# A change to a kernel

A Trainium2 kernel in raw Bass. Each change is traced through the code before it is run; then its result is given, and at the end why.

## The inputs

From the reference program:

~~~python
kernel_name = 'mk_seq_preln_d1_jaxref_r4_332231'
_drawn_inputs = setup_inputs
def setup_inputs(seed: int=0):
    np.random.seed(seed)
    _w = jnp.asarray
    def _L0_attn_setup():
        import jax, jax.numpy as jnp
        import numpy as np
        B, S, QD = (2, 1024, 512)
        H, D = (32, 64)
        INNER = H * D
        key = jax.random.key(seed)
        ks = jax.random.split(key, 6)
        scale = 1.0 / np.sqrt(QD)
        return {'hidden_states': jax.random.normal(ks[0], (B, S, QD), dtype=jnp.float32), 'Wq': jax.random.normal(ks[1], (QD, INNER), dtype=jnp.float32) * scale, 'Wk': jax.random.normal(ks[2], (QD, INNER), dtype=jnp.float32) * scale, 'Wv': jax.random.normal(ks[3], (QD, INNER), dtype=jnp.float32) * scale, 'Wo': jax.random.normal(ks[4], (INNER, QD), dtype=jnp.float32) * (1.0 / np.sqrt(INNER)), 'bo': jax.random.normal(ks[5], (QD,), dtype=jnp.float32) * 0.01}
    _L0_attn_in = _L0_attn_setup()
    def _L0_ffn_setup():
        import jax, jax.numpy as jnp
        import numpy as np
        E, TOP_K, D, H = (8, 2, 512, 352)
        B, S = (2, 512)
        key = jax.random.key(seed)
        ks = jax.random.split(key, 8)
        x = jax.random.normal(ks[0], (B, S, D), dtype=jnp.float32)
        gate_w = jax.random.normal(ks[1], (E, D), dtype=jnp.float32) * (1.0 / np.sqrt(D))
        gate_b = jax.random.normal(ks[2], (E,), dtype=jnp.float32) * 0.01
        bias = jnp.zeros((E,), dtype=jnp.float32)
        w1 = jax.random.normal(ks[3], (E, H, D), dtype=jnp.float32) * (1.0 / np.sqrt(D))
        b1 = jax.random.normal(ks[4], (E, H), dtype=jnp.float32) * 0.01
        w2 = jax.random.normal(ks[5], (E, D, H), dtype=jnp.float32) * (1.0 / np.sqrt(H))
        b2 = jax.random.normal(ks[6], (E, D), dtype=jnp.float32) * 0.01
        return {'x': x, 'gate_w': gate_w, 'gate_b': gate_b, 'bias': bias, 'w1': w1, 'b1': b1, 'w2': w2, 'b2': b2}
    _L0_ffn_in = _L0_ffn_setup()
    _d = {'L0_attn_hidden_states': _L0_attn_in['hidden_states'], 'L0_attn_Wq': _L0_attn_in['Wq'], 'L0_attn_Wk': _L0_attn_in['Wk'], 'L0_attn_Wv': _L0_attn_in['Wv'], 'L0_attn_Wo': _L0_attn_in['Wo'], 'L0_attn_bo': _L0_attn_in['bo'], 'L0_ffn_gate_w': _L0_ffn_in['gate_w'], 'L0_ffn_gate_b': _L0_ffn_in['gate_b'], 'L0_ffn_bias': _L0_ffn_in['bias'], 'L0_ffn_w1': _L0_ffn_in['w1'], 'L0_ffn_b1': _L0_ffn_in['b1'], 'L0_ffn_w2': _L0_ffn_in['w2'], 'L0_ffn_b2': _L0_ffn_in['b2']}
    _x0 = _d['L0_attn_hidden_states']
    _d['L0_attn_hidden_states'] = jax.random.normal(jax.random.fold_in(jax.random.key(seed), 1), (1, 2048, 512), dtype=_x0.dtype)
    del _x0
    return _d
def setup_inputs(seed=0):
    import zlib
    import numpy as np
    out = dict(_drawn_inputs(seed))
    spreads = {'L0_ffn_bias': (0.0, 0.1)}
    factors = {'L0_ffn_b1': 8.0, 'L0_ffn_b2': 8.0}
    for name, (base, spread) in spreads.items():
        noise = np.random.default_rng([zlib.crc32(name.encode()), seed]).standard_normal(out[name].shape)
        drawn = base * np.exp(spread * noise) if base else spread * noise
        out[name] = jnp.asarray(drawn.astype(out[name].dtype))
    for name, factor in factors.items():
        out[name] = (out[name] * factor).astype(out[name].dtype)
    return out
~~~

## The kernel

This version passes the check below. Parts that the changes do not touch are left out, as marked.

~~~python
from contextlib import ExitStack
import concourse.bass as bass
from concourse import mybir
F32 = mybir.dt.float32
F32R = mybir.dt.float32r
BF16 = mybir.dt.bfloat16
F16 = mybir.dt.float16
I32 = mybir.dt.int32
U32 = mybir.dt.uint32
ALU = mybir.AluOpType
ACT = mybir.ActivationFunctionType
AX_X = mybir.AxisListType.X
ds = bass.ds
P = 128
T = 2048
D = 512
INNER = 2048
HD = 64
NT = T // P
FB = D // P
CW = 512
NC = INNER // CW
# ... lines 23 to 27 left out
EH = E * H
HB = 3
HR = H - 2 * P
W1T = EH // P
NS = T * 2 // P + E - 1
TW = NS + 1
EROWS = T // P + 1
# ... lines 35 to 37 left out
KB = 1024
BASE = 16512
def block_kernel(nc, x, Wq, Wk, Wv, Wo, bo, gate_w, gate_b, gbias, w1, b1, w2, b2, out):
    xnT_dram = nc.dram_tensor("xnT_dram", (NT, P, D), F32, kind="Internal").ap()
    xn2_dram = nc.dram_tensor("xn2_dram", (T + P, D), F32, kind="Internal").ap()
    meta_dram = nc.dram_tensor("meta_dram", (MROWS * P, 2), F32, kind="Internal").ap()
    meta_rows = meta_dram.rearrange("(r p) v -> r (p v)", p=P)
    def sb(name, cols, at, dt=F32, parts=P):
        assert at + (2 if dt in (BF16, F16) else 4) * cols <= 229344 - BASE, name
        return nc.alloc_sbuf_tensor_at(name, [parts, cols], dt, offset=BASE + at)
# ... lines 48 to 75 left out
    wq_hi = [sb(f"wq_hi{c}", FB * CW, WQ_HI[c] * KB, F32R) for c in range(NC)]
    wq_lo = [sb(f"wq_lo{c}", FB * CW, WQ_LO[c] * KB, F32R) for c in range(NC)]
# ... lines 78 to 82 left out
    x_in = sb("x_in", D, 170 * KB)
# ... lines 84 to 87 left out
    gw_b = sb("gw_b", 5 * D, 180 * KB)
    gw_late = sb("gw_late", 3 * D, 190 * KB)
    M0 = 200 * KB
    ident = sb("ident", P, M0)
    ones = sb("ones", P, M0 + 512, F32R)
    neg_ident = sb("neg_ident", P, M0 + 512, F32R)
    bd_hi = sb("bd_hi", P, M0 + 1024, F32R)
    bd_lo = sb("bd_lo", P, M0 + 2048, F32R)
    bo_b = sb("bo_b", D, M0 + 3072)
    scores = sb("scores", E, M0 + 5120)
    top8 = sb("top8", E, M0 + 5152)
    topi8 = sb("topi8", E, M0 + 5184, U32)
    gb_b = sb("gb_b", E, M0 + 5760)
    gb2_b = sb("gb2_b", E, M0 + 5792)
    b1_in = sb("b1_in", H, 172 * KB, parts=E)
    gw_in = sb("gw_in", D, 174 * KB, parts=E)
    gwT = sb("gwT", FB * E, M0 + 5216)
    nrec = sb("nrec", 2 * HC, M0 + 5344)
    scores_pe = sb("scores_pe", E, M0 + 5408)
    xn2T = sb("xn2T", D, 201 * KB)
    b2_in = sb("b2_in", P, 174 * KB - 512, parts=FB * E)
    eps = sb("eps", 1, M0 + 5824)
    warm = sb("warm", 1, M0 + 5632)
    st6 = sb("st6", 6, M0 + 5856)
    mv = sb("mv", 2, M0 + 5888)
    rs = sb("rs", 5, M0 + 5920)
    nrm = sb("nrm", 3 * HC, M0 + 5952)
    top = sb("top", NT * E, M0 + 6048)
    topi = sb("topi", NT * E, M0 + 6560, U32)
    slot_token = sb("slot_token", TW, M0 + 7072, I32)
    slot_gate = sb("slot_gate", TW, M0 + 7232)
    tile_expert = sb("tile_expert", TW, M0 + 7392, I32)
    b1T = sb("b1T", HB * E, M0 + 7552)
    b2T = sb("b2T", FB * E, M0 + 7712)
    zero = sb("zero", D, 198 * KB)
    w1_hi = sb("w1_hi", FB * EH, 0, F32R)
    w1_lo = sb("w1_lo", FB * EH, 44 * KB, F32R)
    w2_hi = sb("w2_hi", E * HB * D, 88 * KB, F32R)
    w2_lo = sb("w2_lo", E * HB * D, 136 * KB, F32R)
# ... lines 127 to 133 stand in the diff
    meta_in = sb("meta_in", 2 * P, M0 + 3072)
    R2 = 196 * KB
    used = [R2]
    def small_sb(name, cols, dt=F32):
        at_ = used[0]
        used[0] += -(-(2 if dt is BF16 else 4) * cols // 32) * 32
        assert used[0] <= R2 + 4 * KB
        return sb(name, cols, at_, dt)
    iota_e = small_sb("iota_e", E)
    iota_j = small_sb("iota_j", TW)
    k128 = small_sb("k128", NT)
    tri8 = small_sb("tri8", E * E)
    iota_p = small_sb("iota_p", 1)
    ebase = small_sb("ebase", E)
    idp = small_sb("idp", NT)
    before = small_sb("before", P, BF16)
    ones_b = small_sb("ones_b", P, BF16)
    cum = [small_sb(f"cum{b}", E, BF16) for b in range(2)]
    mask = [small_sb(f"mask{b}", E, BF16) for b in range(2)]
    hot = [small_sb(f"hot{b}", 2 * E) for b in range(2)]
    idx2 = [small_sb(f"idx2{b}", 2) for b in range(2)]
    slot8 = [small_sb(f"slot8{b}", E) for b in range(2)]
    prod = small_sb("prod", 2 * E)
    slot_i = [small_sb(f"slot_i{b}", 2, I32) for b in range(2)]
    vals = [small_sb(f"vals{b}", 4) for b in range(2)]
    iota32 = sb("iota32", P, used[0], I32)
# ... lines 160 to 170 stand in the diff
    near = sb("near", TW, M0 + 6048)
    gate_e = sb("gate_e", TW, M0 + 7840)
    gate_s = sb("gate_s", TW, M0 + 6208)
    gT_hi = sb("gT_hi", D, 184 * KB, F32R)
    gT_lo = sb("gT_lo", D, 186 * KB, F32R)
    h_in = sb("h_in", H, 188 * KB)
    hT = sb("hT", HB * P, 188 * KB + 1408)
    hT_hi = [sb("hT_hi0", HB * P, 190 * KB + 896, F32R), sb("hT_hi1", HB * P, M0 + 5120, F32R)]
# ... lines 179 to 181 left out
    y = sb("y", 2 * D, M0 + 1024)
    with ExitStack() as ctx:
# ... lines 184 to 194 left out
        s_gw = sem("s_gw")
# ... lines 196 to 200 left out
        s_wq = [sem(f"s_wq{i}") for i in range(NC)]
# ... lines 202 to 204 left out
        pool_link = sem("pool_link")
# ... lines 206 to 248 left out
        wq_lo_ready = sem("wq_lo_ready")
# ... lines 250 to 257 left out
        s_xin = sem("s_xin")
        xb_ready = sem("xb_ready")
# ... lines 260 to 265 left out
        xn2T_ready = sem("xn2T_ready")
# ... lines 267 to 270 left out
        r_consts = sem("r_consts")
# ... lines 272 to 274 left out
        s_w1a = sem("s_w1a")
# ... lines 276 to 279 left out
        w_put = sem("w_put")
        w_hi_ready = sem("w_hi_ready")
        w_lo_ready = sem("w_lo_ready")
        neg_ready = sem("neg_ready")
        w_sub_put = sem("w_sub_put")
        w_act_ready = sem("w_act_ready")
        meta_filled = sem("meta_filled")
        s_meta = [sem(f"s_meta{i}") for i in range(2)]
        s_metain = sem("s_metain")
# ... lines 289 to 298 left out
        after_ready = sem("after_ready")
# ... lines 300 to 309 left out
        s_add = [sem(f"s_add{i}") for i in range(2)]
# ... lines 311 to 320 left out
        y_ready = sem("y_ready")
        w1_rows = w1.rearrange("e h d -> (e h) d")
        WSTEPS = W1T + E * HB
        w_bank = lambda k: (pK, pK, pA, pA, pA, pA)[k % 6][:, (0, 1, 0, 1, 2, 3)[k % 6] * 512:((0, 1, 0, 1, 2, 3)[k % 6] + 1) * 512]
        PE_STEPS = [*range(6), 11, 15, 19, 22, 25, 31, 37]
        W1_SUBS = sum(k < W1T for k in PE_STEPS)
        DVE_STEPS = [k for k in range(WSTEPS) if k not in PE_STEPS]
        def w_step(k, w1_to, w2_to, bank):
            if k < W1T:
                return bank.rearrange("p (f n) -> p f n", f=FB), P, \
                    w1_to[:, :].rearrange("p (f n) -> p f n", f=FB)[:, :, k * P:(k + 1) * P]
            e, hb = divmod(k - W1T, HB)
# ... lines 333 to 346 left out
        gw_bank = (pA[:, 0:512], pA[:, 512:1024], gw_late[:, 2 * D:3 * D])
        m_bank = lambda n: pA[:, 0:512] if isinstance(n, int) and n >= NP - 4 else pX[:, :]
        halves = lambda a: a[:, :].rearrange("p (a n) -> p a n", a=2)
        y_bank = lambda i: pA[:, (i - (NS - 2)) * 512:(i - (NS - 3)) * 512] if isinstance(i, int) and i >= NS - 2 else pK[:, 512:1024]
        @block.sync
        def _(sp):
# ... lines 353 to 355 left out
            for g in range(4):
# ... lines 357 to 361 left out
                if g == 0:
                    sp.dma_start(b1_in[:, :], b1).then_inc(s_b, 16)
                    sp.dma_start(b2_in[:, :], b2.rearrange("e (f n) -> (e f) n", n=P)).then_inc(s_b, 16)
                    sp.dma_start(gw_in[:, :], gate_w).then_inc(s_b, 16)
            sp.dma_start(bo_b[:, :], bo.partition_broadcast(P)).then_inc(s_small, 16)
            sp.dma_start(gb_b[:, :], gate_b.partition_broadcast(P)).then_inc(s_small, 16)
            sp.dma_start(gb2_b[:, :], gbias.partition_broadcast(P)).then_inc(s_small, 16)
            for c in range(1, NC):
# ... lines 370 to 380 left out
            sp.wait_ge(wk_lo_ready, NC * FB)
# ... lines 382 to 394 left out
            def next_wq(c):
                sp.wait_ge(wq_hi_ready, 2 * c)
                sp.wait_ge(wq_lo_ready, 2 * c)
# ... lines 398 to 409 left out
            sp.dma_start(x_in[:, :], x[0:P, :]).then_inc(s_xin, 16)
            sp.wait_ge(m_put, NP)
            sp.wait_ge(m_lo_ready, NP)
            sp.wait_ge(meta_src_ready, 1)
            sp.dma_start(meta_rows[0:P, :], meta_src[:, :]).then_inc(meta_filled, 16)
            sp.dma_start(meta_rows[P:MROWS, :], meta_src[0:MROWS - P, :]).then_inc(meta_filled, 16)
            sp.wait_ge(zero_ready, 1)
            sp.dma_start(out[T:T + P, :], zero[:, :]).then_inc(dump_stored, 16)
            sp.dma_start(xn2_dram[T:T + P, :], zero[:, :]).then_inc(dump_stored, 16)
# ... lines 419 to 436 stand in the diff
                sp.dma_start(x_in[:, :], x[ds((t + 1) * P, P), :]).then_inc(s_xin, 16)
                sp.wait_ge(xn2_ready, t)
# ... lines 439 to 444 stand in the diff
                tile_io(t)
            tile_io(NT - 2)
            def load_w2(e):
                sp.dma_start(w2_in[e][:, :].rearrange("p (f n) -> p f n", f=FB)[:, :, 0:H],
                             w2[e].rearrange("(f p) n -> p f n", p=P)).then_inc(s_w2[e], 16)
            sp.wait_ge(q_put, NC * NT - 3)
            load_w1(6, 10, s_w1b)
            sp.wait_ge(q_put, NC * NT - 2)
            load_w1(10, 14, s_w1b)
# ... lines 454 to 457 left out
            sp.wait_ge(q_put, NC * NT - 1)
            load_w1(14, 15, s_w1b)
            sp.wait_ge(q_put, NC * NT)
            load_w1(15, 16, s_w1c)
            load_w2(0)
            load_w2(1)
            sp.wait_ge(dots_done, E * (NT - 2))
            load_w1(17, W1T, s_w1c)
# ... lines 466 to 482 stand in the diff
            sp.wait_ge(s_add[1], 16 * (NS // 2))
            sp.wait_ge(x2_stored, 16 * NT)
            sp.wait_ge(dump_stored, 32)
        @block.gpsimd
        def _(pool):
            pool.memset(ident[:, :], 1.0).then_inc(pool_own, 1)
            pool.wait_ge(pool_own, 1)
            pool.affine_select(ident[:, :], ident[:, :], pattern=[[-1, P]], base=0, channel_multiplier=1,
                               compare_op=ALU.is_equal, fill=0.0).then_inc(ident_ready, 1)
# ... lines 492 to 496 left out
            def link(ins):
                linked[0] += 1
                ins.then_inc(pool_link, 1)
                pool.wait_ge(pool_link, linked[0])
# ... lines 501 to 520 left out
            link(pool.memset(meta_src[:, :], FAR))
            link(pool.iota(iota32[:, :], pattern=[[1, P]], base=T, channel_multiplier=0))
            pool.tensor_copy(meta_src[:, :].rearrange("p (r v) -> p r v", v=2)[:, :, 0], iota32[:, :]).then_inc(meta_src_ready, 1)
# ... lines 524 to 526 left out
            def put_xb(t):
                pool.wait_ge(s_xin, 16 * t + 16)
                if not (isinstance(t, int) and t == 0):
                    pool.wait_ge(x2_ready, t)
                pool.tensor_tensor(xb[:, :], x_in[:, :], bo_b[:, :], ALU.add).then_inc(xb_ready, 1)
            put_xb(0)
            link(pool.iota(iota32[:, 0:E], pattern=[[1, E]], base=0, channel_multiplier=0))
            link(pool.tensor_copy(iota_e[:, :], iota32[:, 0:E]))
            link(pool.iota(iota32[:, 0:TW], pattern=[[1, TW]], base=0, channel_multiplier=0))
            link(pool.tensor_copy(iota_j[:, :], iota32[:, 0:TW]))
            link(pool.iota(iota32[:, 0:NT], pattern=[[P, NT]], base=0, channel_multiplier=0))
            link(pool.tensor_copy(k128[:, :], iota32[:, 0:NT]))
            link(pool.memset(k128[:, 0:1], -1.0))
            link(pool.iota(iota32[:, 0:1], pattern=[[1, 1]], base=0, channel_multiplier=1))
            link(pool.tensor_copy(iota_p[:, :], iota32[:, 0:1]))
            link(pool.iota(iota32[:, 0:NT], pattern=[[P, NT]], base=0, channel_multiplier=1))
            link(pool.tensor_copy(idp[:, :], iota32[:, 0:NT]))
            link(pool.iota(iota32[:, 0:E], pattern=[[EROWS * P, E]], base=0, channel_multiplier=0))
            link(pool.tensor_copy(ebase[:, :], iota32[:, 0:E]))
            link(pool.memset(tri8[:, :], 1.0))
            link(pool.affine_select(tri8[:, :].rearrange("p (a b) -> p a b", a=E), tri8[:, :].rearrange("p (a b) -> p a b", a=E),
                                    pattern=[[1, E], [-1, E]], base=0, channel_multiplier=0,
# ... lines 549 to 559 stand in the diff
            pair2 = lambda a: a[:, :].rearrange("p (c e) -> p c e", c=2)
            over2 = lambda a: a[:, :].unsqueeze(1).to_broadcast([P, 2, E])
            def step(r, i, ins):
                ins.then_inc(route_step, 1)
                pool.wait_ge(route_step, STEPS * r + i)
                pool.nop(nofuse=True)
            def put_mask(r, b, stored):
                pool.wait_ge(top_kept, r + 1)
                pool.nop(nofuse=True)
# ... lines 569 to 571 left out
                pool.tensor_tensor(mask[b][:, :], hot[b][:, 0:E], hot[b][:, E:2 * E], ALU.add).then_inc(mask_ready, 1)
                if stored is not None:
                    pool.wait_ge(s_meta[b], stored)
                    pool.nop(nofuse=True)
# ... lines 576 to 579 left out
            def put_slots(r, b):
                pool.wait_ge(mask_ready, r + 1)
                pool.tensor_tensor(cum[1 - b][:, :], cum[b][:, :], mask[b][:, :], ALU.add).then_inc(cum_ready, 1)
                pool.wait_ge(slot_ready, r + 1)
                step(r, 4, pool.tensor_tensor(pair2(prod), pair2(hot[b]), over2(slot8[b]), ALU.mult))
                step(r, 5, pool.tensor_tensor(pair2(prod)[:, :, 0:4], pair2(prod)[:, :, 0:4], pair2(prod)[:, :, 4:8], ALU.add))
                step(r, 6, pool.tensor_tensor(pair2(prod)[:, :, 0:2], pair2(prod)[:, :, 0:2], pair2(prod)[:, :, 2:4], ALU.add))
                step(r, 7, pool.tensor_tensor(pair2(prod)[:, :, 0:1], pair2(prod)[:, :, 0:1], pair2(prod)[:, :, 1:2], ALU.add))
# ... lines 588 to 605 left out
            def gather(i):
                if i == 0:
                    pool.wait_ge(ids_ready, 1)
                if i >= 2:
                    pool.wait_ge(gT_put, i - 1)
                pool.indirect_dma_start(xg[:, i % 2 * D:(i % 2 + 1) * D], None, xn2_dram,
                                        bass.IndirectOffsetOnAxis(slot_token[:, i:i + 1].bitcast(U32), 0)).then_inc(s_g[i % 2], 16)
# ... lines 613 to 619 stand in the diff
                    pool.nop(nofuse=True)
                elif i >= 2:
# ... lines 622 to 635 stand in the diff
            pool.wait_ge(q_put, NC * NT)
            put_b2(0)
            put_b2(1)
            put_mask(NT - 1, 1, 32 * (NT // 2 - 1))
            put_slots(NT - 1, 1)
            tabled = [0]
            def tab(ins):
                tabled[0] += 1
                ins.then_inc(table_step, 1)
                pool.wait_ge(table_step, tabled[0])
            def fold(a, n):
                while n > 1:
                    n //= 2
                    tab(pool.tensor_tensor(a[:, :, 0:n], a[:, :, 0:n], a[:, :, n:2 * n], ALU.add))
            pool.wait_ge(x2_ready, NT)
            pool.wait_ge(qs_ready, NC * NT)
            pool.wait_ge(o_put, NC * NT)
# ... lines 653 to 660 left out
            tab(pool.tensor_scalar(spare, tiles_of, -1.0, float(EROWS), ALU.mult, ALU.add))
            row8 = small[:, 4 * E:5 * E].unsqueeze(1)
            tab(pool.tensor_tensor(row8, past.unsqueeze(1), spare.unsqueeze(1), ALU.mult))
            fold(row8, E)
            tab(pool.tensor_tensor(row8[:, :, 0:1], row8[:, :, 0:1], iota_p[:, :].unsqueeze(1), ALU.add))
            tab(pool.tensor_scalar(meta_row[:, :].unsqueeze(1), row8[:, :, 0:1], float(MROWS - 1), None, ALU.min))
            for b in range(2):
                pool.wait_ge(s_meta[b], 16 * NT)
            pool.indirect_dma_start(meta_in[:, :], None, meta_rows, bass.IndirectOffsetOnAxis(meta_row[:, :].bitcast(U32), 0)
                                    ).then_inc(s_metain, 16)
# ... lines 671 to 690 stand in the diff
            tab(pool.tensor_scalar(padt[:, 0:NS], padt[:, 0:NS], E - 0.5, None, ALU.is_ge))
            tab(pool.tensor_tensor(same[:, 0:NS - 1], same[:, 0:NS - 1], padt[:, 1:NS], ALU.add))
            tab(pool.tensor_scalar(same[:, :], same[:, :], 1.0, -16.0, ALU.min, ALU.mult))
            tab(pool.tensor_scalar(same2[:, 1:2], same2[:, 0:1], 0.0, None, ALU.is_equal))
            tab(pool.tensor_tensor(same[:, :], same[:, :], add_base[:, :], ALU.add))
            tab(pool.tensor_tensor(same2[:, 0:1], same2[:, 1:2], padt[:, NS - 1:NS], ALU.add))
            tab(pool.tensor_scalar(same2[:, 1:2], same2[:, 0:1], 1.0, -16.0, ALU.min, ALU.mult))
# ... lines 698 to 705 stand in the diff
                    gather(i + 5)
                add_out(i)
        @block.scalar
        def _(act):
            def split_wk(c, b):
                if c == 0:
                    act.wait_ge(s_wk0[b], 16)
                else:
                    act.wait_ge(s_wk, 16 * c)
                at_ = (c * FB + b) * CW
                nc.scalar.copy(wk_hi[:, at_:at_ + CW], wk_in[:, b * CW:(b + 1) * CW]).then_inc(wk_hi_ready, 1)
# ... lines 717 to 722 left out
            def split_xnT(n, t, b):
                if isinstance(n, int) and n < 2:
                    act.wait_ge(xnT_ready, n + 1)
                else:
                    act.wait_ge(kproj_done, n - 1)
                    act.nop(nofuse=True)
# ... lines 729 to 737 left out
                nc.scalar.activation(k_hi[:, b * CW:(b + 1) * CW], pK[:, b * 512:(b + 1) * 512],
                                     ACT.Relu).then_inc(k_hi_ready, 1)
            def put_at(c):
                act.wait_ge(a_done, c * NT + NT)
                for b in range(2):
                    i = nc.scalar.copy(at[:, b * CW:(b + 1) * CW], pA[:, b * 512:(b + 1) * 512])
                i.then_inc(at_act, 1)
# ... lines 745 to 754 stand in the diff
            split_xn(0, 0, 0)
            split_k(0, 0)
            put_xnT(1)
            split_xnT(1, 1, 1)
            sqrt_var(2)
            act.wait_ge(bT_put, 1)
# ... lines 761 to 764 left out
            for n in range(NT):
# ... lines 766 to 769 left out
                for c, b in wk_blocks(n):
                    split_wk(c, b)
# ... lines 772 to 805 left out
            def act_steps(c, j, last):
                for i in range(4):
# ... lines 808 to 810 left out
                    if not (isinstance(n, int) and n == NC * NT - 1):
                        split_xn(n + 1, (0 if last and i == 3 else 4 * j + (i + 1)), 1 - i % 2)
                    if isinstance(c, int) and (j, i) in WQ_SPLIT:
# ... lines 814 to 817 left out
                        half_wq(*divmod(WQ_SPLIT.index((j, i)), 2))
# ... lines 819 to 826 left out
            def half_wq(c, h):
                act.wait_ge(s_wq[c], 16)
                s = slice(h * 2 * CW, (h + 1) * 2 * CW)
                nc.scalar.copy(wq_hi[c][:, s], wk_in[:, s]).then_inc(wq_hi_ready, 1)
            with act.Fori(1, NC - 1) as c:
# ... lines 832 to 835 left out
            at_ready(NC - 1)
            for j in range(4):
                act_steps(NC - 1, j, j == 3)
            act_operands(NP - 4, 0, 32 * (NP // 2 - 2) + 32)
            put_at(NC - 1)
            at_ready(NC)
# ... lines 842 to 872 left out
            half_wq(2, 0)
            half_wq(2, 1)
# ... lines 875 to 882 left out
            act_qs(2, 0)
            act_qsT(1, 1)
            act_part(N + 1)
            act_m(N)
            pair_hi(N + 2)
            last_bd(N + 1)
# ... lines 889 to 901 stand in the diff
            act_m(N + 2)
            act_part(N + 3)
            act_qs(4, 0)
            last_bd(N + 3)
            act_q(5, 1)
            act_qsT(4, 0)
# ... lines 908 to 937 left out
            act.wait_ge(s_gw, 32)
            act.wait_ge(x2_ready, 2)
            act.wait_ge(score_ready, 1)
            for n in range(2):
                i = nc.scalar.copy(gw_bank[n], gw_late[:, n * D:(n + 1) * D])
# ... lines 943 to 950 left out
            def act_tile(t, b):
                for c in range(NC):
# ... lines 953 to 966 left out
            def w_hi(k):
                act.wait_ge(w_put, k + 1)
                src, rows, dst = w_step(k, w1_hi, w2_hi, w_bank(k))
                nc.scalar.copy(dst, src).then_inc(w_hi_ready, 1)
            def w_act_lo(k):
                act.wait_ge(w_sub_put, PE_STEPS.index(k) + 1)
                src, rows, dst = w_step(k, w1_lo, w2_lo, w_bank(k))
                nc.scalar.copy(dst, src).then_inc(w_act_ready, 1)
            act.wait_ge(o_put, NC * NT)
# ... lines 976 to 1016 left out
            act.wait_ge(w_put, W1T + 3 * (E - 1))
# ... lines 1018 to 1027 left out
            with act.Fori(1, NS - 1) as i:
                act_tile_e(i)
            act_tile_e(NS - 1, last=True)
        @block.vector
        def _(dve):
            def newton_rstd(n):
# ... lines 1034 to 1036 left out
                nc.vector.tensor_scalar(rs[:, 2:3], mv[:, 1:2], EPS, rs[:, 1:2], ALU.add, ALU.mult).then_inc(rstd_step, 1)
# ... lines 1038 to 1040 left out
                nc.vector.tensor_scalar(rs[:, 4:5], rs[:, 3:4], 1.5, rs[:, 1:2], ALU.add, ALU.mult).then_inc(rstd_step, 1)
                dve.wait_ge(rstd_step, 4 * n + 4)
            def stats(src, n):
                nc.vector.bn_stats(st6[:, :], src).then_inc(bn_stats_done, 1)
                dve.wait_ge(bn_stats_done, n + 1)
                dve.nop(nofuse=True)
# ... lines 1047 to 1058 left out
            def split_wk(c, b):
                dve.wait_ge(wk_hi_ready, c * FB + b + 1)
                at_ = (c * FB + b) * CW
                lo(wk_lo[:, at_:at_ + CW], wk_in[:, b * CW:(b + 1) * CW], wk_hi[:, at_:at_ + CW]).then_inc(wk_lo_ready, 1)
# ... lines 1063 to 1076 left out
            def add_k(c, n, b):
# ... lines 1078 to 1081 left out
                acc = kacc[:, ds(c * CW, CW)]
                nc.vector.scalar_tensor_tensor(out=acc, in0=pK[:, b * 512:(b + 1) * 512], scalar=0.0, in1=acc,
                                               op0=ALU.max, op1=ALU.add).then_inc(kacc_done, 1)
            def put_at(c):
                dve.wait_ge(a_done, c * NT + NT)
                for b in range(2, 4):
                    i = nc.vector.tensor_copy(at[:, b * CW:(b + 1) * CW], pA[:, b * 512:(b + 1) * 512])
# ... lines 1089 to 1097 stand in the diff
            split_xn(0, 0, 0)
            split_k(0, 0)
            layernorm1(2, 0)
            split_xnT(1, 1, 1)
            add_k(0, 0, 0)
            for n in range(NT):
                if n > 0:
# ... lines 1105 to 1107 left out
                for c, b in wk_blocks(n):
                    split_wk(c, b)
# ... lines 1110 to 1125 left out
            def dve_kvT(n):
# ... lines 1127 to 1129 left out
                nc.vector.tensor_tensor(ksum[:, ds(n * P, P)], pT[:, 256:256 + P], part[:, P:2 * P], ALU.add)
                nc.vector.tensor_tensor(kvT[:, :], pT[:, 0:P], part[:, 0:P], ALU.add).then_inc(kv_ready, 1)
# ... lines 1132 to 1143 left out
            def half_wq(c, h):
                dve.wait_ge(wq_hi_ready, 2 * c + h + 1)
                s = slice(h * 2 * CW, (h + 1) * 2 * CW)
                lo(wq_lo[c][:, s], wk_in[:, s], wq_hi[c][:, s]).then_inc(wq_lo_ready, 1)
            def dve_chunk(c):
                for j in range(4):
                    for i in range(4):
# ... lines 1151 to 1154 left out
                        if not (isinstance(n, int) and n == NC * NT - 1):
                            split_xn(n + 1, (4 * j + i + 1) % NT, 1 - i % 2)
                        if isinstance(c, int) and (j, i) in WQ_SPLIT:
                            half_wq(*divmod(WQ_SPLIT.index((j, i)), 2))
# ... lines 1159 to 1166 left out
            with dve.Fori(1, NC - 1) as c:
                dve_chunk(c)
            dve_chunk(NC - 1)
            heads = lambda a: a.rearrange("p (h d) -> p h d", h=HC)
            def dve_q(m, c, b):
# ... lines 1172 to 1177 left out
                nc.vector.tensor_reduce(nrm[:, 0:HC], heads(qs[:, b * CW:(b + 1) * CW]), AX_X, ALU.add).then_inc(nsum_ready, 1)
# ... lines 1179 to 1186 left out
            def dve_qx(t, b):
                dve.wait_ge(xnT_hi_ready, t + (NC * NT + 1))
                s = slice(b * D, (b + 1) * D)
                lo(xnT_lo[:, s], xnT_in[:, :], xnT_hi[:, s]).then_inc(xnT_lo_ready, 1)
            def residual(t):
                dve.wait_ge(o_put, 7 if isinstance(t, int) and t == 0 else 4 * t + 4)
                dve.wait_ge(xb_ready, t + 1)
# ... lines 1194 to 1196 left out
                nc.vector.tensor_tensor(x2[:, :], o, xb[:, :], ALU.add).then_inc(x2_ready, 1)
# ... lines 1198 to 1203 left out
            def dots(t, first, last):
                dve.wait_ge(xn2_ready, t + 1)
                for e in range(first, last):
                    w = gw_b[:, e * D:(e + 1) * D] if e < 5 else gw_bank[e - 5]
# ... lines 1208 to 1214 left out
            def put_scores(t):
# ... lines 1216 to 1221 left out
                nc.vector.tensor_tensor(s, dots_of, gb_b[:, :], ALU.add).then_inc(score_sum, 1)
                dve.wait_ge(score_sum, t + 1)
                nc.vector.tensor_tensor(s, s, gb2_b[:, :], ALU.add).then_inc(score_ready, 1)
                dve.wait_ge(score_ready, t + 1)
                dve.nop(nofuse=True)
                nc.vector.max(top8[:, :], s).then_inc(top_done, 1)
                dve.wait_ge(top_done, t + 1)
                dve.nop(nofuse=True)
# ... lines 1230 to 1238 left out
            half_wq(2, 0)
# ... lines 1240 to 1243 left out
            dve_bd(N)
            dve_qsT(0, 0)
            half_wq(2, 1)
            dve_qsT(1, 1)
            dve_kvT(N + 1)
            dve_m(N)
            pair_lo(N + 2)
# ... lines 1251 to 1261 stand in the diff
            dve_kvT(N + 3)
            dve_m(N + 2)
            dve_bd(N + 3)
            dve_q(5, 2, 1)
            dve_qsT(4, 0)
            dve_q(6, 3, 0)
# ... lines 1268 to 1273 left out
            def put_slot8(r, b):
                dve.wait_ge(rank_put, r + 1)
                dve.wait_ge(r_consts, 1)
                nc.vector.tensor_tensor(slot8[b][:, :], pT[:, 0:E], ebase[:, :], ALU.add).then_inc(slot_ready, 1)
# ... lines 1278 to 1294 left out
            dve.wait_ge(s_gw, 32)
# ... lines 1296 to 1315 left out
            def dve_tile(t, b):
                for c in range(NC):
# ... lines 1318 to 1340 left out
            put_scores(NT - 2)
            x2_stats(NT - 1)
            layernorm2(NT - 1)
            def w_lo(k):
                dve.wait_ge(w_hi_ready, k + 1)
                src, rows, dst = w_step(k, w1_lo, w2_lo, w_bank(k))
# ... lines 1347 to 1353 stand in the diff
                c8 = by8(cmp[:, 0:E * E])
                v.tensor_copy(n_e[:, :], pT[:, E:2 * E]).then_inc(tiles_step, 1)
                dve.wait_ge(tiles_step, 1)
                v.tensor_tensor(c16, wide(n_e[:, :], NT), many(k128[:, :], E), ALU.is_gt).then_inc(tiles_step, 1)
                dve.wait_ge(tiles_step, 2)
                v.tensor_reduce(tiles_of, c16, AX_X, ALU.add).then_inc(tiles_step, 1)
# ... lines 1360 to 1362 left out
                v.tensor_reduce(up_to, c8, AX_X, ALU.add).then_inc(up_to_ready, 1)
# ... lines 1364 to 1369 left out
            lo_steps(11, META_AT)
            dve.wait_ge(meta_put, 1)
            v.tensor_copy(slot_token[:, :], pX[:, 0:TW]).then_inc(ids_ready, 1)
            v.tensor_copy(far[:, :], pX[:, TW:2 * TW]).then_inc(far_ready, 1)
            lo_steps(META_AT, WSTEPS - 2)
            def hT_fill():
                dve.wait_ge(w_put, WSTEPS)
# ... lines 1377 to 1379 left out
            def put_gates():
                dve.wait_ge(exp_ready, 1)
                v.tensor_scalar(far[:, :], gate_e[:, :], 1.0, None, ALU.add).then_inc(gate_sum, 1)
# ... lines 1383 to 1397 left out
            def dve_y(i, b, added):
                dve.wait_ge(y_put, i + 1)
                if not (isinstance(i, int) and i < 2):
                    dve.wait_ge(s_add[b], added)
                v.tensor_scalar(y[:, b * D:(b + 1) * D], y_bank(i), slot_gate[:, ds(i, 1)], None,
                                ALU.mult).then_inc(y_ready, 1)
            dve_gT(0)
            for k in range(WSTEPS - 2, WSTEPS):
                w_lo(k)
            hT_fill()
            dve_gT(1)
            dve_hT(0, 0)
            put_gates()
# ... lines 1411 to 1416 stand in the diff
                dve_hT(i, i % 2)
            with dve.Fori(2, NS // 2) as h:
                for b in range(2):
                    dve_gT(2 * h + (b + 1))
                    dve_y(2 * h + (b - 2), b, 16 * h - 16)
                    dve_hT(2 * h + b, b)
            dve_y(NS - 3, 0, 16 * (NS // 2) - 16)
            dve_hT(NS - 1, 0)
            dve_y(NS - 2, 1, 16 * (NS // 2) - 16)
            dve.wait_ge(gT_put, NS - 1)
            dve.wait_ge(y_put, NS)
            v.tensor_scalar(y_last[:, :], y_bank(NS - 1), slot_gate[:, NS - 1:NS], None, ALU.mult).then_inc(y_ready, 1)
        @block.tensor
        def _(pe):
# ... lines 1431 to 1527 left out
            with pe.Fori(1, NC - 1) as c:
                pe_chunk(c)
            pe_chunk(NC - 1)
            def project_q(m, t, c, b):
                if c == 0:
                    pe.wait_ge(xnT_lo_ready, t + (NC * NT + 1))
                if isinstance(m, int) and m < 8:
                    pe.wait_ge(wq_lo_ready, 2 * c + 2)
                if isinstance(m, int) and m < 2:
                    pe.wait_ge(kacc_done, NC * NT)
# ... lines 1538 to 1552 left out
            def times_m(m, c, b, o):
# ... lines 1554 to 1556 left out
                for j in range(CB):
                    last = three(o, two((qsT_hi, qsT_lo), b * CW + j * P, P),
                                 two((m_hi, m_lo), (c * CB + j) * D, D), c == 0 and j == 0, c == NC - 1 and j == CB - 1)
# ... lines 1560 to 1626 left out
            def rank(r, b):
                pe.wait_ge(r_consts, 1)
# ... lines 1629 to 1632 left out
                nc.tensor.matmul(pT[:, 0:E], before[:, :], mask[b][:, :], start=True, stop=False)
                i = nc.tensor.matmul(pT[:, 0:E], ones_b[:, :], cum[b][:, :], start=False, stop=True)
                if isinstance(r, int) and r == NT - 1:
                    nc.tensor.matmul(pT[:, E:2 * E], ones_b[:, :], mask[b][:, :], start=True, stop=False)
                    i = nc.tensor.matmul(pT[:, E:2 * E], ones_b[:, :], cum[b][:, :], start=False, stop=True)
                i.then_inc(rank_put, 1)
            def pe_tile(t, b):
                for c in range(NC):
# ... lines 1641 to 1648 left out
            for c in range(NC):
# ... lines 1650 to 1661 left out
            def raw(k, whole):
                bank = w_bank(k)
                for b in range(FB):
                    if k < W1T:
                        w, src = P, w1_in[k][:, b * P:(b + 1) * P]
                    else:
                        e, hb = divmod(k - W1T, HB)
# ... lines 1669 to 1673 left out
            def w_transpose(k):
                if k == 0:
                    pe.wait_ge(s_w1a, 16 * 6)
                    pe.wait_ge(q_ready, NC * NT)
# ... lines 1678 to 1685 left out
                elif k - 6 in DVE_STEPS:
                    pe.wait_ge(w_lo_ready, DVE_STEPS.index(k - 6) + 1)
                if k >= W1T and (k - W1T) % HB == 0:
                    e = (k - W1T) // HB
                    pe.wait_ge(s_w2[e], 16)
                    pe.wait_ge(b2_put, e + 1)
                raw(k, True).then_inc(w_put, 1)
            def subtract_hi(k):
                pe.wait_ge(w_hi_ready, k + 1)
                raw(k, False)
                dst, rows, hi = w_step(k, w1_hi, w2_hi, w_bank(k))
                nc.tensor.matmul(dst, neg_ident[0:rows, 0:rows], hi, start=False, stop=True).then_inc(w_sub_put, 1)
# ... lines 1698 to 1723 left out
            rank(NT - 1, 1)
            def meta_transpose():
                pe.wait_ge(s_metain, 16)
                m = meta_in[0:TW, :].rearrange("p (r v) -> p r v", v=2)
                nc.tensor.transpose(pX[:, 0:TW], m[:, :, 0], ident[0:TW, 0:TW])
                nc.tensor.transpose(pX[:, TW:2 * TW], m[:, :, 1], ident[0:TW, 0:TW]).then_inc(meta_put, 1)
            for k in range(16, WSTEPS - 2):
# ... lines 1731 to 1737 stand in the diff
                if not (isinstance(i, int) and i == 0):
                    pe.wait_ge(gT_lo_ready, i)
                for n in range(FB):
                    last = nc.tensor.transpose(pT[:, n * P:(n + 1) * P], xg[:, b * D + n * P:b * D + (n + 1) * P], ident[:, :])
                last.then_inc(gT_put, 1)
            def pe_h(i, e):
                pe.wait_ge(gT_lo_ready, i + 1)
# ... lines 1745 to 1758 left out
            def pe_y(i, b, e):
                pe.wait_ge(hT_lo_ready, i + 1)
                if not (isinstance(i, int) and (i == 0 or i >= NS - 2)):
                    pe.wait_ge(y_ready, i)
# ... lines 1763 to 1767 left out
                                 n == 0, n == HB - 1)
                last.then_inc(y_put, 1)
            def expert(i):
                return pe.value_load(tile_expert[0:1, ds(i, 1)], min_val=0, max_val=E - 1)
            pe_gT(0, 0)
            for k in range(WSTEPS - 2, WSTEPS):
# ... lines 1774 to 1780 stand in the diff
            pe_hT(0)
# ... lines 1782 to 1787 stand in the diff
                    pe_h(i, expert(i))
                    pe_gT(2 * h + (b + 1), 1 - b)
                    pe_y(2 * h + (b - 2), b, expert(2 * h + (b - 2)))
                    pe_hT(i)
            pe_h(NS - 1, expert(NS - 1))
            pe_y(NS - 3, 0, expert(NS - 3))
            pe_hT(NS - 1)
            pe_y(NS - 2, 1, expert(NS - 2))
            pe_y(NS - 1, 0, expert(NS - 1))
_NAMES = ["attn_hidden_states", "attn_Wq", "attn_Wk", "attn_Wv", "attn_Wo", "attn_bo",
          "ffn_gate_w", "ffn_gate_b", "ffn_bias", "ffn_w1", "ffn_b1", "ffn_w2", "ffn_b2"]
def kernel(**inputs):
# ... lines 1800 to 1804 left out
    for name in _NAMES:
        a = np.ascontiguousarray(inputs["L0_" + name])
        if name == "attn_hidden_states":
            a = a.reshape(T, D)
        arrays[f"in_{name}"] = a
        args.append(nc.dram_tensor(f"in_{name}", a.shape, F32, kind="ExternalInput").ap())
    args.append(nc.dram_tensor("out", (T + P, D), F32, kind="ExternalOutput").ap())
    block_kernel(nc, *args)
    r = _run(nc, [arrays], core_ids=[0])
    return r.results[0]["out"][:T].reshape(1, T, D)
~~~

## The check

Each version is built for the chip and then run in the instruction-level simulator with its race detector on. The run must end, and the outputs must be finite and agree with the reference within bounds. A version can fail by a data race, a semaphore race, a deadlock, NaN or inf, wrong values, a read of memory that it has not written, or a refusal by the build. The simulator fills memory that was never written with NaN and refuses most reads of bytes that still belong to an earlier tile.

## Change 1, to the kernel above

~~~diff
--- before.py
+++ after.py
@@ -127,7 +127,7 @@
     w1_at = [(n * KB) for n in (152, 154, 156, 158, 190, 192, *range(104, 122, 2), 134, 136, 194, 182, 184, 186, 188)]
     w1_in = [sb(f"w1_in{k}", D, w1_at[k]) for k in range(W1T)]
     W2C = H + 1
-    w2_at = [122 * KB, 122 * KB + 5664, 156 * KB, 156 * KB + 5664, 156 * KB + 2 * 5664, 156 * KB + 3 * 5664,
+    w2_at = [122 * KB, 122 * KB + 5664, 156 * KB + 5664, 156 * KB, 156 * KB + 2 * 5664, 156 * KB + 3 * 5664,
              184 * KB, 184 * KB + 5664]
     w2_in = [sb(f"w2_in{e}", FB * W2C, w2_at[e]) for e in range(E)]
     meta_src = sb("meta_src", 2 * P, M0 + 1024)
@@ -160,11 +160,13 @@
     cmp = small_sb("cmp", TW * E)
     small = small_sb("small", 6 * E)
     meta_row = small_sb("meta_row", 1, I32)
-    padt = small_sb("padt", TW)
-    add_base = small_sb("add_base", NS)
-    same = small_sb("same", NS)
+    AT_END = 195 * KB + 384
+    padt = sb("padt", TW, AT_END)
+    add_base = sb("add_base", NS, AT_END + 160)
+    same = sb("same", NS, AT_END + 320)
+    add_iota = sb("add_iota", TW, AT_END + 320, I32)
     n_e = small_sb("n_e", E)
-    same2 = small_sb("same2", 2)
+    same2 = sb("same2", 2, AT_END + 480)
     add_after = sb("add_after", NS, M0 + 6656, I32)
     add_last = sb("add_last", 1, M0 + 6976, I32)
     far = sb("far", TW, M0 + 6816)
@@ -419,18 +421,20 @@
             def load_w1(first, last, s_w1):
                 for k in range(first, last):
                     sp.dma_start(w1_in[k][:, :], w1_rows[k * P:(k + 1) * P, :]).then_inc(s_w1, 16)
-            gw_rows = gate_w.rearrange("e d -> (e d)")
-            sp.dma_start(gw_late[:, :], gw_rows[5 * D:].partition_broadcast(P)).then_inc(s_gw, 16)
-            sp.dma_start(gw_b[:, :], gw_rows[0:5 * D].partition_broadcast(P)).then_inc(s_gw, 16)
-            sp.wait_ge(wq_lo_ready, 2 * NC)
-            load_w1(0, 4, s_w1a)
-            sp.wait_ge(xb_ready, 1)
-            sp.dma_start(x_in[:, :], x[P:2 * P, :]).then_inc(s_xin, 16)
-            def tile_io(t):
+            def next_xnT(t):
                 sp.wait_ge(xnT_hi_ready, t + (NC * NT + 2))
                 sp.wait_ge(xnT_lo_ready, t + (NC * NT + 2))
                 if not isinstance(t, int) or t + 2 < NT:
                     sp.dma_start(xnT_in[:, :], xnT_dram[ds(t + 2, 1)].rearrange("a p n -> (a p) n")).then_inc(s_xnTin, 16)
+            next_xnT(1)
+            gw_rows = gate_w.rearrange("e d -> (e d)")
+            sp.dma_start(gw_late[:, :], gw_rows[5 * D:].partition_broadcast(P)).then_inc(s_gw, 16)
+            sp.dma_start(gw_b[:, :], gw_rows[0:5 * D].partition_broadcast(P)).then_inc(s_gw, 16)
+            sp.wait_ge(xb_ready, 1)
+            sp.dma_start(x_in[:, :], x[P:2 * P, :]).then_inc(s_xin, 16)
+            def tile_io(t):
+                if not (isinstance(t, int) and t == 1):
+                    next_xnT(t)
                 sp.wait_ge(x2_ready, t)
                 sp.dma_start(out[ds((t - 1) * P, P), :], x2[:, :]).then_inc(x2_stored, 16)
                 sp.wait_ge(xb_ready, t + 1)
@@ -439,6 +443,8 @@
                 sp.dma_start(xn2_dram[ds((t - 1) * P, P), :], xn2[:, :]).then_inc(xn2_stored, 16)
             tile_io(1)
             tile_io(2)
+            sp.wait_ge(wq_lo_ready, 2 * NC)
+            load_w1(0, 4, s_w1a)
             sp.wait_ge(gw_put, 1)
             load_w1(4, 6, s_w1a)
             with sp.Fori(3, NT - 2) as t:
@@ -466,17 +472,20 @@
             sp.wait_ge(o_put, NC * NT)
             load_w1(16, 17, s_w1c)
             sp.wait_ge(x2_ready, NT)
+            load_w2(2)
+            load_w2(4)
             sp.dma_start(out[(NT - 1) * P:NT * P, :], x2[:, :]).then_inc(x2_stored, 16)
             sp.wait_ge(xn2_ready, NT)
             sp.dma_start(xn2_dram[(NT - 1) * P:NT * P, :], xn2[:, :]).then_inc(xn2_stored, 16)
             sp.wait_ge(w_sub_put, 4)
+            load_w2(3)
             sp.wait_ge(xn2T_put, 2)
             sp.wait_ge(x2_stored, 16 * NT)
             sp.wait_ge(xn2_stored, 16 * NT)
-            for e in range(2, 6):
-                load_w2(e)
+            load_w2(5)
             sp.wait_ge(w_put, W1T)
             sp.wait_ge(w_sub_put, W1_SUBS)
+            sp.wait_ge(s_metain, 16)
             for e in range(6, E):
                 load_w2(e)
             sp.wait_ge(s_add[0], 16 * (NS // 2 + 1))
@@ -549,11 +558,9 @@
                                     compare_op=ALU.is_ge, fill=0.0))
             link(pool.memset(cum[0][:, :], 0.0))
             link(pool.memset(ones_b[:, :], 1.0))
-            link(pool.affine_select(before[:, :], ones_b[:, :], pattern=[[1, P]], base=0, channel_multiplier=-1,
-                                    compare_op=ALU.is_gt, fill=0.0))
             pool.wait_ge(dump_stored, 32)
-            link(pool.iota(iota32[:, 0:TW], pattern=[[16, TW // 2], [0, 2]], base=16, channel_multiplier=0))
-            pool.tensor_copy(add_base[:, :], iota32[:, 0:NS]).then_inc(r_consts, 1)
+            pool.affine_select(before[:, :], ones_b[:, :], pattern=[[1, P]], base=0, channel_multiplier=-1,
+                               compare_op=ALU.is_gt, fill=0.0).then_inc(r_consts, 1)
             pool.wait_ge(r_consts, 1)
             pool.wait_ge(meta_filled, 32)
             STEPS = 8
@@ -613,7 +620,6 @@
             def add_out(i):
                 if i >= 3:
                     other = pool.value_load(add_after[0:1, i - 1:i], min_val=16, max_val=16 * NS)
-                pool.wait_ge(y_ready, i + 1)
                 if i == NS - 1:
                     last = pool.value_load(add_last[0:1, 0:1], min_val=16, max_val=16 * NS)
                     pool.wait_ge(s_add[i % 2], last)
@@ -622,14 +628,14 @@
                     pool.wait_ge(s_add[i % 2], 16 * (i // 2))
                 if i >= 3:
                     pool.wait_ge(s_add[1 - i % 2], other)
+                    pool.nop(nofuse=True)
                 elif i >= 1:
                     pool.wait_ge(s_add[1 - i % 2], 16)
-                if i == NS - 1:
-                    pool.nop(nofuse=True)
-                    pool.wait_ge(y_ready, i + 1)
+                pool.wait_ge(y_ready, i + 1)
                 rows = y_last[:, :] if i == NS - 1 else y[:, i % 2 * D:(i % 2 + 1) * D]
                 pool.indirect_dma_start(out, bass.IndirectOffsetOnAxis(slot_token[:, i:i + 1].bitcast(U32), 0),
-                                        rows, None, bounds_check=T - 1, oob_is_err=False, compute_op=ALU.add).then_inc(s_add[i % 2], 16)
+                                        rows, None, bounds_check=T - 1, oob_is_err=False,
+                                        compute_op=ALU.add).then_inc(s_add[i % 2], 16)
             def put_b2(e):
                 pool.tensor_copy(w2_in[e][:, :].rearrange("p (f n) -> p f n", f=FB)[:, :, H:H + 1],
                                  b2T[:, e * FB:(e + 1) * FB].unsqueeze(2)).then_inc(b2_put, 1)
@@ -671,20 +677,24 @@
             tab(pool.tensor_tensor(by8(cmp[:, :]), wide(iota_j[:, :], E), many(up_to, TW), ALU.subtract))
             tab(pool.tensor_scalar(by8(cmp[:, :]), by8(cmp[:, :]), 0.0, None, ALU.is_ge))
             fold(by8(cmp[:, :]), E)
+            pool.wait_ge(w_put, W1T)
+            pool.wait_ge(w_sub_put, W1_SUBS)
             tab(pool.tensor_copy(padt[:, :].unsqueeze(2), by8(cmp[:, :])[:, :, 0:1]))
             pool.tensor_scalar(tile_expert[:, :], padt[:, :], float(E - 1), None, ALU.min).then_inc(experts_ready, 1)
-            pool.wait_ge(w_put, W1T)
-            pool.wait_ge(w_sub_put, W1_SUBS)
             put_b2(6)
             put_b2(7)
             gather(0)
+            gather(1)
             pool.wait_ge(far_ready, 1)
             pool.tensor_scalar(near[:, :], far[:, :], 0.0, -2.0, ALU.max, ALU.mult).then_inc(gate_step, 1)
             pool.wait_ge(gate_step, 1)
             pool.tensor_tensor(gate_e[:, :], near[:, :], far[:, :], ALU.add).then_inc(gate_step, 1)
             pool.tensor_scalar(gate_s[:, :], far[:, :], 0.0, None, ALU.is_le).then_inc(gate_step, 1)
             pool.wait_ge(gate_step, 3)
+            gather(2)
             pool.wait_ge(experts_ready, 1)
+            tab(pool.iota(add_iota[:, :], pattern=[[16, TW // 2], [0, 2]], base=16, channel_multiplier=0))
+            tab(pool.tensor_copy(add_base[:, :], add_iota[:, 0:NS]))
             tab(pool.tensor_tensor(same[:, :], padt[:, 1:TW], padt[:, 0:NS], ALU.subtract))
             tab(pool.tensor_scalar(same[:, :], same[:, :], 0.0, None, ALU.is_equal))
             tab(pool.tensor_tensor(same2[:, 0:1], padt[:, NS - 1:NS], padt[:, NS - 3:NS - 2], ALU.subtract))
@@ -698,8 +708,7 @@
             tab(pool.tensor_scalar(add_last[:, :], same2[:, 1:2], float(16 * (NS // 2)), None, ALU.add))
             pool.tensor_copy(add_after[:, :], same[:, :]).then_inc(after_ready, 1)
             pool.wait_ge(after_ready, 1)
-            gather(1)
-            for i in range(2, 5):
+            for i in range(3, 5):
                 gather(i)
             for i in range(NS):
                 if i + 5 < NS:
@@ -745,10 +754,11 @@
             act.wait_ge(consts_ready, 1)
             nc.scalar.activation(warm[:, :], eps[:, :], ACT.Sqrt)
             sqrt_var(0)
-            for b in range(3):
-                split_wk(0, b)
+            split_wk(0, 0)
+            split_wk(0, 1)
             put_xnT(0)
             split_xnT(0, 0, 0)
+            split_wk(0, 2)
             split_wk(0, 3)
             sqrt_var(1)
             act.wait_ge(xn_kept, 1)
@@ -889,13 +899,13 @@
             act_q(3, 1)
             last_operands(N + 2)
             act_qsT(2, 0)
-            half_wq(3, 0)
             act_qs(3, 1)
             act_part(N + 2)
             act_m(N + 1)
             pair_hi(N + 3)
             last_bd(N + 2)
             last_operands(N + 3)
+            half_wq(3, 0)
             act_qsT(3, 1)
             half_wq(3, 1)
             act_q(4, 0)
@@ -1089,9 +1099,10 @@
                 i.then_inc(at_dve, 1)
             dve.wait_ge(s_first, 16)
             layernorm1(0, 0)
-            for b in range(3):
-                split_wk(0, b)
+            split_wk(0, 0)
+            split_wk(0, 1)
             split_xnT(0, 0, 0)
+            split_wk(0, 2)
             split_wk(0, 3)
             dve.wait_ge(s_x[0], 48)
             layernorm1(1, 1)
@@ -1251,11 +1262,11 @@
             dve_bd(N + 1)
             dve_q(3, 1, 1)
             dve_qsT(2, 0)
-            half_wq(3, 0)
             dve_kvT(N + 2)
             dve_m(N + 1)
             pair_lo(N + 3)
             dve_bd(N + 2)
+            half_wq(3, 0)
             dve_qsT(3, 1)
             half_wq(3, 1)
             dve_q(4, 2, 0)
@@ -1347,7 +1358,7 @@
                 hi = w_step(k, w1_hi, w2_hi, w_bank(k))[2]
                 nc.vector.tensor_tensor(dst, src, f(hi), ALU.subtract).then_inc(w_lo_ready, 1)
             v = nc.vector
-            META_AT = 30
+            META_AT = 32
             lo_steps = lambda a, b: [w_lo(k) for k in range(a, b) if k in DVE_STEPS]
             def tiles_per_expert():
                 c16 = cmp[:, 0:E * NT].rearrange("p (e k) -> p e k", e=E)
@@ -1411,6 +1422,7 @@
             dve_gT(2)
             dve_hT(1, 1)
             dve.wait_ge(gates_ready, 1)
+            dve.wait_ge(after_ready, 1)
             for i in range(2, 4):
                 dve_gT(i + 1)
                 dve_y(i - 2, i % 2, 0)
@@ -1731,7 +1743,7 @@
                 w_transpose(k)
                 if k - 2 in PE_STEPS:
                     subtract_hi(k - 2)
-                if k == 33:
+                if k == 35:
                     meta_transpose()
             def pe_gT(i, b):
                 pe.wait_ge(s_g[b], 16 * (i // 2) + 16 if isinstance(i, int) else 8 * i + (16 - 8 * b))
@@ -1774,7 +1786,7 @@
                 w_transpose(k)
             pe.wait_ge(experts_ready, 1)
             first_experts = [expert(i) for i in range(2)]
-            pe.wait_ge(w_lo_ready, len(DVE_STEPS))
+            pe.wait_ge(w_lo_ready, len(DVE_STEPS) - 2)
             pe.wait_ge(w_act_ready, len(PE_STEPS))
             pe_h(0, first_experts[0])
             pe_gT(1, 1)
@@ -1782,6 +1794,7 @@
             pe_h(1, first_experts[1])
             pe_gT(2, 0)
             pe_hT(1)
+            pe.wait_ge(w_lo_ready, len(DVE_STEPS))
             with pe.Fori(1, NS // 2) as h:
                 for b in range(2):
                     i = 2 * h + b
~~~

### Trace

1. The hunks, in order.
 - `w2_at`: experts 2 and 3 swap slots.
 - `padt`, `add_base`, `same` and `same2` leave `small_sb` for `AT_END`; `add_iota` is new there; `n_e` slides down.
 - SP: `next_xnT(1)` precedes the gate DMAs; `load_w1(0, 4)` follows `tile_io(2)`.
 - SP tail: w2 loads 2, 4, 3, 5, with a new `s_metain` wait before 6 and 7.
 - Pool constants: `add_base` goes, and `before` now carries `r_consts`.
 - `add_out`: the `y_ready` wait comes last.
 - Pool table: the `w_put`/`w_sub_put` waits come before `padt`; gathers 1 and 2 come earlier; `add_base` is built late.
 - ACT and DVE: `split_wk(0, 2)` follows `split_xnT(0, 0, 0)`; `half_wq(3, 0)` moves later.
 - `META_AT` goes 30 to 32, the meta transpose k 33 to 35; DVE waits `after_ready`; PE's `w_lo_ready` wait is split.

2. Sizes. NS = 4096/128 + 7 = 39, TW = 40, W1T = 22, WSTEPS = 46. `w2_in` is 4*353*4 = 5648 bytes. Slot 156K covers `w1_in[2]` and `w1_in[3]`; the next slot is 161.53K to 167.05K. Does any early load hit live w1 rows? Expert 3 now owns 156K, and its load follows `sp.wait_ge(w_sub_put, 4)`, meaning steps 0 to 3 have had both PE reads of their rows. Expert 2's slot misses all `w1_at` entries. Closed for w1.

3. `load_w2(2)` and `load_w2(4)` follow only `x2_ready, NT`. Expert 4 spans 156K+11328 to 156K+16976, about 167.06K to 172.58K, including `x_in` at 170K. The last `x_in` read is `put_xb(15)`; `residual` waits `xb_ready, t + 1` before incrementing `x2_ready`, so that read is over. The other tenants of 160K to 170K and of 172K upward are in lines left out, so that part stays unproved. Expert 5 remains behind both store waits.

4. `put_b2(e)` writes column H, bytes 1408, 2820, 4232, 5644 of its slot, disjoint from the load's `0:H`. In slot 156K the first two fall in live w1 rows. PE counts `b2_put, e + 1`, so the puts run in expert order. The old `put_b2(2)` wrote 156K, and any guard for it had to precede it; the write there is now `put_b2(3)`, later on the same engine. Lines 653 to 660 are left out, but this move only delays the sensitive write.

5. `AT_END` = 195K+384. `padt` takes 160 bytes, `add_base` 156, `same` 156, `add_iota` 160 (at +320 to +480), `same2` 8 at +480. The end is 195K+872, inside 196K. `w1_in[17]` (194K to 196K) and the third part of `gw_late` lie underneath. The first write is the `padt` copy, now after `pool.wait_ge(w_put, W1T)` and the `w_sub_put` wait, so every transpose of w1 rows has finished reading; the row-17 load itself preceded its transpose. `w2_in[7]` ends at 184K+11312 = 195K+48, below. `hT_hi0` ends at 190K+2432; the addresses in lines 179 to 181 are left out.

6. `add_iota` shares bytes with `same`. The order is iota, copy to `add_base`, then the first `same` write, each through `tab`, which waits `table_step`. The iota is int32 on Pool and the copy casts to float, as the other constants do. `add_base` has its writer before `same + add_base`. Closed.

7. `r_consts`: `before` reads `ones_b`, whose memset was linked. The `affine_select` now increments `r_consts` itself, so PE's `rank` sees both matrices finished. `zero` (198K up) overlaps `cmp`, `small` and `n_e`. `pool.wait_ge(dump_stored, 32)` still precedes `r_consts`, and `n_e` is written from `pT` after `rank`. Its new address, R2+3232, is still covered by that chain. Closed.

8. SP start: does `next_xnT(1)` block? It waits for both counts at 1 + 66 = 67. `dve_qx(t)` waits 65 + t for hi, so 67 is qx(2). The DMA then loads tile 3. If qx(2) stood behind `dve.wait_ge(s_gw, 32)`, or behind residual 1, which needs the second `x_in` load, SP would hang. Tile-0 residual needs only `xb` 0, loaded earlier. The qx(2) calls are in lines left out; no printed line puts them behind `s_gw`. Open, with no cycle shown.

9. `load_w1(0, 4)` keeps `wq_lo_ready, 2 * NC`. PE's first w1 step waits `s_w1a, 16 * 6`, and `load_w1(4, 6)` still waits `gw_put`. ACT's `gw_put` path as printed needs `s_gw`, `x2_ready, 2` and `score_ready, 1`, none from w1. Six increments remain. Closed.

10. `half_wq(3, 0)` moves after `last_operands(N + 3)` on ACT and after `dve_bd(N + 2)` on DVE. Counts hi 7 and 8 stay in the same order. The DMA for c = 3 needs only halves of c = 2. PE asks for 8 at c = 3, and `half_wq(3, 1)` was already after this point on both engines. The early `split_wk` pairs keep order 0, 1, 2, 3, so `wk_hi_ready` values b + 1 hold. Closed on the printed lines.

11. Meta at k = 35. PE at 35 needs `w_lo_ready` for step 29; DVE has done every DVE step below 32 before waiting `meta_put`. Step 34 opens expert 4, so `b2_put` must reach 5: no put of experts 2 to 5 stands between the metain DMA and `put_b2(6)`, so they precede it. Load 4 needs only `x2_ready`. Loads 6 and 7 wait `s_metain`, whose gather depends on neither. PE needs expert 6 at k = 40, later. No cycle.

12. Gathers. `gather(1)` was behind `far_ready` and Pool table work; now it is behind `ids_ready` and the w1 waits. It uses the second `xg` half and `s_g[1]`. `gather(2)` waits `gT_put, 1`, so PE has passed `s_g[0]` at 16 and read half 0. That transpose follows k = 43, requiring `put_b2(6)` and `put_b2(7)`, both before `gather(0)`. `after_ready` now depends on `gT_put` 1, but PE and DVE reach it without `after_ready`. DVE's new wait stands after `gates_ready`, whose Pool inputs finish at `gate_step` 3, before `gather(2)`. No deadlock.

13. `add_out`: at i = 2 it waits `s_add[0]` 16, `s_add[1]` 16, `y_ready` 3. At i = 4 it waits 32 on `s_add[0]` and the table value on the other. At i = 38 it waits `last`, `other`, then 39. The Trainium skill's DMA page wants one semaphore per transfer in flight; each parity has its previous add full before the next issues, except where `last` governs as before. Accumulates to one row stay guarded by the same values. DVE's `y` needs only earlier adds. Closed.

14. PE's wait at `len(DVE_STEPS) - 2`: steps 44 and 45 may still be read by DVE. They are expert 7's second and third w2 blocks; `pe_h` uses w1, and the full wait precedes the loop with the first `pe_y`. Their banks are 44 % 6 = 2 and 45 % 6 = 3, `pA` columns 0 to 1023. Could `pe_h` or `pe_hT` write there? The Trainium skill's PSUM page makes same-bank overlap an error. `pe_y(NS - 2)` writes `pA[:, 0:512]` after `pe_hT(NS - 1)` while waiting only `hT_lo_ready` 38, so bank 0 cannot be the transpose's bank. The bank of `pe_h` is left out, as is proof for bank 1; `gT` uses `pT`.

15. Weighing. No printed line gives a fault. Three places rest on unseen lines: tenants under `w2_in[4]`, qx(2) before `s_gw`, and the PSUM banks of `pe_h` and `pe_hT`. The riskiest new access is `padt` over `w1_in[17]`, closed by `pool.wait_ge(w_put, W1T)` placed before its write. The forecast is a pass, with a race as the likeliest alternative.

Verdict before the run: it passes the check (chance of passing: 77 in 100).

### Result

The version passed the check. It also gave the right result on a Trainium2 chip.

## Why change 1 passed

A near version failed with a data race:

~~~text
RaceCondition: Single-core race (core 0)
WRITE(xn2T_113) without proper synchronization with prior op WRITE(add_base_194) which is Pool instruction #62, but this WRITE is only synchronized with Pool instructions through #42.
Prior Instruction I-567 :  PL TensorCopy wait:S[pool_link]>=21 out=[dt.float32@add_base_194_set:[[39, 128], [1, 39]]] in=[dt.int32@iota32_189_set:[[128, 128], [1, 39]]]  update:S[r_consts]++1
Current Instruction I-2744 : ACT TensorCopy wait:S[meta_filled]>=32 out=[dt.float32@xn2T_113_set:[[512, 128], [1, 512]]] in=[dt.float32@pT_set:[[512, 128], [1, 512]]]  update:S[xn2T_ready]++1
~~~

From that version to this one:

~~~diff
--- before.py
+++ after.py
@@ -161,9 +161,11 @@
     small = small_sb("small", 6 * E)
     meta_row = small_sb("meta_row", 1, I32)
-    padt = sb("padt", TW, M0 + 2048)
-    add_base = sb("add_base", NS, M0 + 2208)
-    same = sb("same", NS, M0 + 2368)
+    AT_END = 195 * KB + 384
+    padt = sb("padt", TW, AT_END)
+    add_base = sb("add_base", NS, AT_END + 160)
+    same = sb("same", NS, AT_END + 320)
+    add_iota = sb("add_iota", TW, AT_END + 320, I32)
     n_e = small_sb("n_e", E)
-    same2 = sb("same2", 2, M0 + 2528)
+    same2 = sb("same2", 2, AT_END + 480)
     add_after = sb("add_after", NS, M0 + 6656, I32)
     add_last = sb("add_last", 1, M0 + 6976, I32)
@@ -557,9 +559,7 @@
             link(pool.memset(cum[0][:, :], 0.0))
             link(pool.memset(ones_b[:, :], 1.0))
-            link(pool.affine_select(before[:, :], ones_b[:, :], pattern=[[1, P]], base=0, channel_multiplier=-1,
-                                    compare_op=ALU.is_gt, fill=0.0))
             pool.wait_ge(dump_stored, 32)
-            link(pool.iota(iota32[:, 0:TW], pattern=[[16, TW // 2], [0, 2]], base=16, channel_multiplier=0))
-            pool.tensor_copy(add_base[:, :], iota32[:, 0:NS]).then_inc(r_consts, 1)
+            pool.affine_select(before[:, :], ones_b[:, :], pattern=[[1, P]], base=0, channel_multiplier=-1,
+                               compare_op=ALU.is_gt, fill=0.0).then_inc(r_consts, 1)
             pool.wait_ge(r_consts, 1)
             pool.wait_ge(meta_filled, 32)
@@ -678,8 +678,8 @@
             tab(pool.tensor_scalar(by8(cmp[:, :]), by8(cmp[:, :]), 0.0, None, ALU.is_ge))
             fold(by8(cmp[:, :]), E)
+            pool.wait_ge(w_put, W1T)
+            pool.wait_ge(w_sub_put, W1_SUBS)
             tab(pool.tensor_copy(padt[:, :].unsqueeze(2), by8(cmp[:, :])[:, :, 0:1]))
             pool.tensor_scalar(tile_expert[:, :], padt[:, :], float(E - 1), None, ALU.min).then_inc(experts_ready, 1)
-            pool.wait_ge(w_put, W1T)
-            pool.wait_ge(w_sub_put, W1_SUBS)
             put_b2(6)
             put_b2(7)
@@ -694,4 +694,6 @@
             gather(2)
             pool.wait_ge(experts_ready, 1)
+            tab(pool.iota(add_iota[:, :], pattern=[[16, TW // 2], [0, 2]], base=16, channel_multiplier=0))
+            tab(pool.tensor_copy(add_base[:, :], add_iota[:, 0:NS]))
             tab(pool.tensor_tensor(same[:, :], padt[:, 1:TW], padt[:, 0:NS], ALU.subtract))
             tab(pool.tensor_scalar(same[:, :], same[:, :], 0.0, None, ALU.is_equal))
~~~

The delicate point is where `add_base` lives and when Pool writes it. In the near version it stood at `M0 + 2208`, inside `xn2T`, which covers 201K to 203K (`M0 + 1024` to `M0 + 3072`). The early `pool.tensor_copy(add_base[:, :], iota32[:, 0:NS])` was Pool instruction #62. The ACT write of `xn2T` was ordered with Pool only through #42, so two writes met on the same bytes.

The passing version moves the four table buffers to `AT_END`, 195K+384 to 195K+872, clear of `xn2T`. It also builds `add_base` late, from `add_iota`, and lets the `before` select carry `r_consts`.

The new place lies over `w1_in[17]` (194K to 196K). `pool.wait_ge(w_put, W1T)`, now ahead of the `padt` copy, puts every Pool write there behind PE's transposes of w1. Step 17 is not in `PE_STEPS`, so it has no second PE read. Removing that wait is not run.

In the kernel before the change, `add_base` came from `small_sb`, also clear of `xn2T`. The overlap and the writes come from the code, and the missing order from the message.

The trace in hindsight. The forecast was right. Steps 5 and 6 decided it: the `AT_END` sums recount, and `w_put` and the `tab` chain order the new writes. They never compared the place with `xn2T`, the buffer in the near race.

Step 3 is false in "The other tenants of 160K to 170K and of 172K upward are in lines left out": `w2_lo` (136K to 184K), which lies over both ranges, `b1_in` at 172K and `gw_in` at 174K are printed. Expert 4's slot runs 592 bytes past 172K, into `b1_in`.

Steps 3, 4, 8 and 14 rest partly on left-out lines; in step 14 "waiting only `hT_lo_ready` 38" is a guess, since part of `pe_y` is left out. In the simulator the pass settles the doubts about expert 4's other tenants, `next_xnT(1)` before `s_gw`, and the banks of `pe_h` and `pe_hT`.

To carry over. When a buffer moves to an address shared with others, list every tenant of its bytes and check its earliest write, here the near version's early copy into `add_base`, against each tenant's accesses; moving that write later on its queue can put it behind a wait that covers the last read.
